# A change to a kernel

A Trainium2 kernel in raw Bass. Each change is traced through the code before it is run; then its result is given, and at the end why.

## The inputs

The reference program's inputs, by name, type and shape:

~~~text
x: float32 [12500, 32]
src: int32 [200000]
dst: int32 [200000]
edge_attr3_2x32: float32 [200000, 2, 32]
edge_attr_4: float32 [200000, 4]
edge_attr_8: float32 [200000, 8]
L0_gnn_W1: float32 [32, 32]
L0_gnn_b1: float32 [32]
L0_gnn_W2s: float32 [32, 64]
L0_gnn_b2s: float32 [64]
L0_gnn_W2d: float32 [32, 64]
L0_gnn_b2d: float32 [64]
L0_gnn_attn: float32 [1, 2, 32]
L2_gnn_W1: float32 [8, 64]
L2_gnn_b1: float32 [64]
L2_gnn_W2: float32 [64, 64]
L2_gnn_b2: float32 [64]
L2_gnn_W3: float32 [64, 256]
L2_gnn_b3: float32 [256]
L2_gnn_Ws: float32 [8, 8]
L2_gnn_Wv: float32 [8, 8]
L3_gnn_w: float32 [4, 32, 32]
L3_gnn_fc_w: float32 [1, 64]
L3_gnn_fc_b: float32 [1]
L3_gnn_bias: float32 [32]
~~~

## The kernel

This version passes the check below. Parts that the changes do not touch are left out, as marked.

~~~python
import concourse.bass as bass
from concourse import mybir
from contextlib import ExitStack
F32 = mybir.dt.float32
I32 = mybir.dt.int32
BF16 = mybir.dt.bfloat16
ALU = mybir.AluOpType
ACT = mybir.ActivationFunctionType
AX = mybir.AxisListType
NODES, REAL_EDGES, FEAT = 12500, 200000, 32
EP = 128
EDGES = EP * 1568
COLS = EDGES // EP
CH = 16
# ... lines 15 to 19 left out
NP = 128
# ... lines 21 to 23 left out
GR = 4
# ... lines 25 to 31 left out
class Chain:
# ... lines 33 to 37 left out
    def mark(self, ins):
        self.link(ins)
        return self.n
    def until(self, n):
        self.eng.wait_ge(self.sem, n)
# ... lines 43 to 52 left out
class Kernel:
# ... lines 54 to 66 left out
    def own(self, name):
        self.owned += 1
        return self.stack.enter_context(self.nc.semaphore(f"{name}_{self.owned}"))
# ... lines 70 to 90 left out
    def wait(self, eng, who, *needs):
        ticking = False
        values = [value if isinstance(value, int) else eng.to_reg(value) for value in needs[1::2]]
        for sem, value in zip(needs[0::2], values):
            if isinstance(value, int):
                if value > 0:
                    eng.wait_ge(sem, value)
            else:
                eng.wait_ge(sem, value)
                ticking = True
        if ticking:
            eng.sem_inc(self.sem("tick_" + who), 1)
# ... lines 103 to 114 left out
def cols(t):
    return bass.ds(t * CH, CH)
def cols2(i):
    return bass.ds(i * (2 * CH), 2 * CH)
def build(nc, A, out):
    top = ExitStack()
    with top:
        K = Kernel(nc, top)
# ... lines 123 to 126 left out
        def sb(stack, name, shape, dt=F32):
            return stack.enter_context(nc.sbuf_tensor(once(name), shape, dt))
        def ps(stack, name, shape, dt=F32):
            return stack.enter_context(nc.psum_tensor(once(name), shape, dt))
# ... lines 131 to 137 left out
        before = sb(top, "before", [128, 128])
# ... lines 139 to 183 left out
        with ExitStack() as st:
# ... lines 185 to 188 left out
            chain_v, chain_p = K.sem("chain_v"), K.sem("chain_p")
# ... lines 190 to 230 left out
        class EdgeMasks:
# ... lines 232 to 237 left out
            def scratch(self, st, ends=None, rows=None, key=None):
# ... lines 239 to 248 left out
                self.rows = ps(st, "rows", [128, 2, 512]) if rows is None else rows
# ... lines 250 to 299 left out
        def node_stage(begin, finish, n_out=FEAT, operand=None, weights=None, gather=None, normal=None, then=None, stores=None, place=None, exps=None, mend=None):
# ... lines 301 to 306 left out
            with ExitStack() as st:
# ... lines 308 to 315 left out
                for n, (_, _, outs) in enumerate(products):
                    spread_w.append(None if wide else sb(st, f"spread_w{n}", [128, 4 * outs]))
                    turned_ps.append(ps(st, f"turned_ps{n}", [128, most, 128]))
                    turned.append(sb(st, f"turned{n}", [128, most, 128]))
                    prod.append(ps(st, f"prod{n}", [NP, -(-SET * outs // 512) * 512]))
# ... lines 321 to 326 left out
                if mend is not None:
# ... lines 328 to 332 left out
                    turn = ps(st, "turn", [FEAT, EP])
                    back = ps(st, "back", [EP, FEAT])
                    rest = [ps(st, f"rest{g}", [NP, SET, FEAT]) for g in range(2)]
                    tails_in, tails_turned, carried, carries_back, carries_spread, rest_made = (K.sem(n) for n in (
                        "tails_in", "tails_turned", "carried", "carries_back", "carries_spread", "rest_made"))
                spread_in, zeroed, begun, varied, rooted, renewed, done, stored, chain_v = (K.sem(n) for n in (
                    "spread_in", "zeroed", "begun", "varied", "rooted", "renewed", "done", "stored0", "chain_v"))
# ... lines 340 to 377 left out
                def _(pe):
# ... lines 379 to 386 left out
                    for g, at in enumerate(sets):
# ... lines 388 to 393 left out
                        for n, (source, w, outs) in enumerate(products):
# ... lines 395 to 398 left out
                            for q, (b, m) in enumerate(pieces):
                                piece = source[:, at.start + b, :] if wide else source[:, at.start + b:at.start + b + m, :].rearrange("p b f -> p (b f)")
                                last = nc.tensor.transpose(turned_ps[n][0:128 if wide else m * FEAT, q, :], piece, ident[:, :])
                            last.then_inc(n_turned[n], 1)
# ... lines 403 to 405 left out
                            for q, (b, m) in enumerate(pieces):
                                k = 128 if wide else m * FEAT
                                last = nc.tensor.matmul(prod[n][:, b * outs:(b + m) * outs], turned[n][0:k, q, :],
                                                        w if wide else spread_w[n][0:k, 0:m * outs], start=True, stop=True)
                            last.then_inc(n_prod[n], 1)
                @block.scalar
                def _(act):
# ... lines 413 to 416 left out
                    def copy(n, g):
                        act.wait_ge(n_turned[n], g + 1)
                        if g:
                            act.wait_ge(n_prod[n], g)
                        pieces = pieces_of(sets[g])
                        full = [q for q, (b, m) in enumerate(pieces) if wide or m == 4]
                        if len(full) < len(pieces):
                            part = pieces[-1][1] * FEAT
                            nc.scalar.copy(turned[n][0:part, len(full), :], turned_ps[n][0:part, len(full), :])
                        nc.scalar.copy(turned[n][:, 0:len(full), :], turned_ps[n][:, 0:len(full), :]).then_inc(n_copied[n], 1)
                    for g in range(SETS):
# ... lines 428 to 431 left out
                        if weights is not None:
                            copy(0, g)
                        if normal == "after":
                            root(g)
                        if then:
                            copy(1, g)
                @block.vector
                def _(dve):
                    c = Chain(dve, chain_v)
# ... lines 441 to 503 left out
        class ListSums:
            def __init__(self, st, width, tables, beside):
                self.width, self.tables, self.beside = width, [edge_rows(table) for table in tables], beside
                held = ps(st, "fresh", [EP, -(-width * (CH + 1) // 512) * 512])
# ... lines 508 to 526 left out
            def store(self, act, t, k, i):
                K.wait(act, "act", self.scanned, t + 1, self.stored[k], i * 16)
                nc.scalar.copy(self.rows[:, k, :, self.width:], self.beside[k]).then_inc(self.tops_copied, 1)
                nc.scalar.copy(self.rows[:, k, :, 0:self.width], self.run[k][:, :, 1:CH + 1].rearrange("p f c -> p c f")).then_inc(self.copied, 1)
                K.wait(act, "act", self.copied, t + 1)
                act.dma_start(self.tables[k][:, cols(i), :], self.rows[:, k, :, :]).then_inc(self.stored[k], 16)
# ... lines 533 to 535 left out
        class RowSums:
            def __init__(self, st, table, buffers=1):
                self.table, self.buffers = edge_rows(table), buffers
                fresh = [ps(st, f"fresh{k}", [EP, FEAT, CH]) for k in range(buffers)]
# ... lines 540 to 548 left out
            def start(self):
                for k in range(2):
                    last = nc.vector.memset(self.keep[k][:, :, 0], 0.0)
                return [last, nc.vector.memset(self.run[1][:, :, CH - 1], 0.0)]
            def mask(self, act, t, k):
                K.wait(act, "act", self.scanned, t - 1)
                flags = by_dst.cont[:, bass.ds(t * CH + 1, CH - 1)].unsqueeze(1).to_broadcast([EP, FEAT, CH - 1])
                nc.scalar.copy(self.keep[k][:, :, 1:CH], flags).then_inc(self.kept, 1)
            def carry(self, c, t, k):
                return c.mark(nc.vector.tensor_tensor(self.so_far[:, :], self.run[1 - k][:, :, CH - 1],
                                                      by_dst.cont[:, bass.ds(t * CH, 1)].to_broadcast([EP, FEAT]), ALU.mult))
            def begin(self, c, k):
                return c.mark(nc.vector.tensor_tensor(self.fresh[k][:, :, 0], self.fresh[k][:, :, 0], self.so_far[:, :], ALU.add))
# ... lines 562 to 568 left out
            def store(self, act, t, k, i):
# ... lines 570 to 573 left out
                nc.scalar.copy(self.rows[:, k * CH:(k + 1) * CH, :], self.run[k][:, :, :].rearrange("p f c -> p c f")).then_inc(self.copied, 1)
# ... lines 575 to 579 left out
        class Spread:
            def __init__(self, st, width, table, masks, psum=False, init=None):
# ... lines 582 to 585 left out
                if psum:
                    held = ps(st, "sheld", [EP, -(-width * (CH + 1) // 512) * 512])
# ... lines 588 to 595 left out
                self.laid, self.spread = K.sem("spread_laid"), K.sem("spread_done")
# ... lines 597 to 605 left out
            def start(self):
                for k in range(2):
                    last = nc.vector.memset(self.keep[k][:, :, 0], 0.0)
                first = self.fresh[0][:, :, 0] if self.psum else self.run[1][:, :, CH]
                return [last, nc.vector.tensor_copy(first, self.init[:, :])]
            def load(self, eng, who, p):
                K.wait(eng, who, self.laid, 2 * p)
                eng.dma_start(self.raw[:, :, :], self.table[:, cols2(p), :]).then_inc(self.raw_in, 16)
            def lay(self, act, t, k, i):
                K.wait(act, "act", self.spread, t - 1)
                flags = self.masks.cont[:, cols(t)].unsqueeze(1).to_broadcast([EP, self.width, CH])
                nc.scalar.copy(self.keep[k][:, :, 1:CH + 1], flags)
# ... lines 618 to 621 left out
                nc.scalar.copy(self.fresh[k][:, :, 1:CH + 1], self.raw[:, k * CH:(k + 1) * CH, :].rearrange("p c f -> p f c")).then_inc(self.laid, 1)
            def scan(self, dve, c, t, k):
                if not self.psum:
                    c.step(nc.vector.tensor_copy(self.fresh[k][:, :, 0], self.run[1 - k][:, :, CH]))
                K.wait(dve, "dve", self.laid, t + 1)
# ... lines 627 to 632 left out
        class SegmentSoftmax:
            def __init__(self, st, e, n_heads, floor):
# ... lines 635 to 645 left out
                self.turn = ps(st, "turn", [n_heads, 2, 512])
                self.back = ps(st, "back", [EP, 2, 512])
# ... lines 648 to 711 left out
        class Starts:
            def __init__(self, st, banks, lists):
                self.counts, self.block_tot, self.start_of, self.end_f = (sb(st, name, [NP, NB]) for name in (
                    "counts", "block_tot", "start_of", "end_f"))
                self.cnt_ps = [ps(banks, f"cnt_ps{n}", [NP, 512])[:, 0:NB] for n in range(lists)]
                sum_ps = ps(banks, "sum_ps", [NP, 512])
# ... lines 718 to 726 left out
            def prefix(self, dve, c, n, first, last, has, base, edges):
# ... lines 728 to 737 left out
                c.link(nc.vector.tensor_copy(last[:, :], end_f[:, :]))
# ... lines 739 to 749 left out
        class Ranks:
            def __init__(self, st, which, chunks, iota, then=None, after=None):
# ... lines 752 to 762 left out
                turn_bank = ps(st, "turn_bank", [NP, 512])
                self.turn_ps = turn_bank[:, 0:GR * 64].bitcast(BF16).rearrange("p (g e) -> p g e", g=GR)
                self.place_ps = turn_bank[:, 384:384 + NB]
                self.own_ps = ps(st, "own_ps", [EP, GR, EP])
                self.cross_ps = ps(st, "cross_ps", [EP, 2, 512])
                self.rank_ps = [ps(st, f"rank_ps{k}", [EP, GR, NB]) for k in range(2)]
# ... lines 769 to 776 left out
            def turn(self, pe, n, k, q):
                K.wait(pe, "pe", self.turned_sb, n, self.place_out, n)
                for g in range(GR):
                    last = nc.tensor.transpose(self.turn_ps[:, g, 0:EP], self.hot_lo[k][:, q * GR + g, :], identb[0:EP, 0:EP])
                last.then_inc(self.turned, 1)
            def rank(self, pe, n, k, q):
                s = q % 2
                K.wait(pe, "pe", self.selected, GR * (n - 1), self.copied_same, n + 1)
                for b in range(GR):
# ... lines 786 to 790 left out
                    last = nc.tensor.matmul(o, self.own_same[s][:, b, :], self.hot_hi[k][:, q * GR + b, :], start=False, stop=True)
                last.then_inc(self.ranked, 1)
# ... lines 793 to 796 left out
            def group(self, pe, r, k, q, last_chunk):
# ... lines 798 to 810 left out
                for a in range(GR - 1):
                    bank, at = self.cross(a, a + 1)
                    later = hot_tb[:, a + 1:GR, :].rearrange("p c e -> p (c e)")
                    last = nc.tensor.matmul(self.cross_ps[:, bank, at:at + (GR - 1 - a) * EP], hot_tb[:, a, :], later, start=True, stop=True)
                last.then_inc(self.samed, 1)
# ... lines 816 to 820 left out
                for g in range(GR):
                    last = nc.tensor.matmul(self.place_ps, self.hot_lo[k][:, q * GR + g, :], self.hot_hi[k][:, q * GR + g, :],
                                            start=False, stop=g == GR - 1)
                last.then_inc(self.placed, 1)
# ... lines 825 to 830 left out
            def take_turned(self, act, n, q):
                K.wait(act, "act", self.turned, n + 1, self.ranked, n - (GROUPS - 1))
                nc.scalar.copy(self.hot_tb[q][:, :, :], self.turn_ps[:, :, 0:EP])
                nc.scalar.copy(self.hot_t[q][:, :, :], self.turn_ps[:, :, 0:EP]).then_inc(self.turned_sb, 1)
            def begin_act(self, act):
                nc.scalar.copy(self.place_sb[0][:, :], base_src[self.which][:, :]).then_inc(self.place_out, 1)
                self.take_turned(act, 0, 0)
            def count_on(self, act, r, k, q, last_chunk):
# ... lines 839 to 843 left out
                nc.scalar.copy(self.cross_same[s][:, :, :], self.cross_ps[:, :, 0:3 * EP]).then_inc(self.copied_same, 1)
                K.wait(act, "act", self.placed, n + 1, self.ranked, n - (GROUPS - 2))
                turning = self.after is not None and n + 1 == self.after * GROUPS
                nc.scalar.copy(self.place_sb[(q + 1) % GROUPS][:, :], base_src[self.then][:, :] if turning else self.place_ps).then_inc(self.place_out, 1)
# ... lines 848 to 850 left out
            def compare(self, lo, hi, t, k, done):
                nc.vector.tensor_tensor(self.hot_lo[k][:, :, :], self.iota[:, 0:128].unsqueeze(1).to_broadcast([EP, CH, 128]),
                                        lo[:, cols(t)].unsqueeze(2).to_broadcast([EP, CH, 128]), ALU.is_equal)
                nc.vector.tensor_tensor(self.hot_hi[k][:, :, :], self.iota[:, 0:NB].unsqueeze(1).to_broadcast([EP, CH, NB]),
                                        hi[:, cols(t)].unsqueeze(2).to_broadcast([EP, CH, NB]), ALU.is_equal).then_inc(done, 1)
# ... lines 856 to 866 left out
        w_agg = sb(top, "w1", [FEAT, FEAT])
        b_agg = sb(top, "b1", [NP, FEAT])
# ... lines 869 to 884 left out
        with ExitStack() as st:
            w, bias = w_first, b_first
            f_s = sb(st, "f_s", [NP, NB, 64])
            def project(c, at, product):
                for half, f in enumerate((f_s, f_d)):
                    side = slice(64 * half, 64 * half + 64)
                    c.link(nc.vector.tensor_tensor(f[:, at, :], product[:, :, side], bias[:, side].unsqueeze(1).to_broadcast([NP, blocks(at), 64]), ALU.add))
# ... lines 892 to 896 left out
        with ExitStack() as st:
# ... lines 898 to 900 left out
            with ExitStack() as time:
# ... lines 902 to 904 left out
                iota_ps = ps(time, "iota_ps", [EP, 512])
                with ExitStack() as banks:
                    N = Starts(time, banks, 2)
                    edge_ps = ps(banks, "edge_ps", [128, 2, 512])
                by_dst.scratch(time, dst_ends, edge_ps, alpha[:, 0, :])
                R = Ranks(time, PTRS, chunks_of(PTRS, 0, PAIRS), iota_ps)
            with ExitStack() as time:
                en_back = [sb(time, f"en_back{s}", [EP, 2 * CH, 64]) for s in range(2)]
                zw = ps(time, "zw", [EP, CH, 64])
                fifth = sb(time, "fifth", [EP, CH, 64])
                r_ps = ps(time, "r_ps", [EP, CH, 64])
                y_top = ps(time, "y_top", [EP, 512])[:, 0:CH * HEADS0].rearrange("p (c h) -> p c h", h=HEADS0)
# ... lines 917 to 920 left out
            gathered = [K.own(f"gathered{k}") for k in range(2)]
# ... lines 922 to 924 left out
            cleared, added, tilted, scored, hots, counted, chain_v, loaded, posed_ahead, brought, multiplied, lowered, base_kept = (
                K.sem(n) for n in ("cleared", "added", "tilted", "scored", "hots", "counted", "chain_v", "loaded", "posed_ahead",
# ... lines 927 to 933 left out
            def _(sp):
                sp.dma_start(attn[:, :], on_all(A["L0_gnn_attn"].rearrange("a h f -> (a h f)"), EP)).then_inc(loaded, 16)
                by_dst.load(sp)
                def body(p, s):
                    K.wait(sp, "sp", gathered[s], p * (BOTH // 2) + (BOTH // 2 if s else BOTH), stored, 16 * p)
# ... lines 939 to 942 left out
            def _(pool):
                def body(p, s):
                    K.wait(pool, "pool", stored, 16 * (p - 1))
                    for g in range(2 * CH):
                        if g % 8 == 0:
                            keep_step(p, g // 4)
                        pool.indirect_dma_start(en[s][:, g, :], None, tab_s0,
                                                bass.IndirectOffsetOnAxis(ap=src_i[:, p * 2 * CH + g:p * 2 * CH + g + 1], axis=0)).then_inc(gathered[s], 16)
# ... lines 951 to 969 left out
            def _(act):
# ... lines 971 to 977 left out
                def lay_rows(t, i, s, k):
                    K.wait(act, "act", rows_in, max(2 * 16, 16 * i + 16) if isinstance(i, int) else 16 * i + 16, multiplied, t)
                    nc.scalar.copy(r_ps[:, :, :], r_in[s][:, k * CH:(k + 1) * CH, :]).then_inc(brought, 1)
# ... lines 981 to 997 left out
                nc.scalar.copy(base_src[PTRS][:, :], R.place_sb[0][:, :]).then_inc(base_kept, 1)
# ... lines 999 to 1032 left out
            def _(pe):
                by_dst.turn(pe)
                def count(n, t, k):
                    K.wait(pe, "pe", hots, t + 1)
                    for g in range(CH):
                        last = nc.tensor.matmul(N.cnt_ps[n], R.hot_lo[k][:, g, :], R.hot_hi[k][:, g, :], start=False, stop=False)
                    last.then_inc(counted, 1)
# ... lines 1040 to 1057 left out
            def _(dve):
                c = Chain(dve, chain_v)
# ... lines 1060 to 1086 left out
                def keep(r, k):
                    c.link(nc.vector.tensor_copy(ends_ahead[:, cols(r)], dst_i[:, cols(R.chunk(r))]))
                    K.wait(dve, "dve", R.selected, (r + 1) * CH)
                    c.step(nc.vector.tensor_copy(pos_ahead[:, cols(r)], R.pos[k][:, :]))
# ... lines 1091 to 1112 left out
                def body(i, s):
                    for k in range(2):
# ... lines 1115 to 1120 left out
                        K.wait(dve, "dve", brought, t + 1)
# ... lines 1122 to 1125 left out
                        topped = c.mark(nc.vector.tensor_reduce(y_top, y_heads, AX.X, ALU.max))
                        K.wait(dve, "dve", tilted, t + 1)
                        sloped = c.mark(nc.vector.tensor_tensor(zw[:, :, :], zw[:, :, :], fifth[:, :, :], ALU.max))
                        c.until(topped)
                        nc.vector.tensor_tensor(y_heads, y_heads, y_top.unsqueeze(3).to_broadcast([EP, CH, HEADS0, FEAT]), ALU.subtract).then_inc(lowered, 1)
                        c.until(sloped)
                        weighted = c.mark(nc.vector.tensor_tensor(zw[:, :, :], zw[:, :, :], attn[:, :].unsqueeze(1).to_broadcast([EP, CH, 64]), ALU.mult))
                        c.until(weighted)
                        nc.vector.tensor_reduce(alpha[:, :, cols(t)].rearrange("p h c -> p c h"),
# ... lines 1135 to 1142 left out
        with ExitStack() as st:
            y_in = [sb(st, f"y{s}", [EP, 2 * CH, 64]) for s in range(2)]
            ZS = 4
            z = [sb(st, f"z{n}", [EP, CH, 64]) for n in range(ZS)]
            total = sb(st, "total", [EP, CH, HEADS0])
            small_ps = ps(st, "small_ps", [EP, 512])
# ... lines 1149 to 1152 left out
            S = RowSums(st, sums, buffers=2)
# ... lines 1154 to 1157 left out
            weighted, exped, divided, added, chain_v = (
                K.sem(n) for n in ("weighted", "exped", "divided", "heads_added", "chain_v"))
# ... lines 1160 to 1172 left out
            def _(pool):
                to_send = (AHEAD - SENT) * CH
                sent_by = lambda t: SENT * CH + t * to_send // (2 * PAIRS)
                def weigh(t, p, s, k):
# ... lines 1177 to 1179 left out
                    at = alpha[:, :, cols(t)].rearrange("p h c -> p c h").unsqueeze(3).to_broadcast([EP, CH, HEADS0, FEAT])
# ... lines 1181 to 1189 left out
            def _(pe):
                def add_heads(t, k):
                    K.wait(pe, "pe", divided, t + 1, S.scanned, t - 1)
                    for n in range(HEADS0):
                        last = nc.tensor.matmul(S.message(k), ident[0:EP, 0:EP], z[t % ZS][:, :, n * FEAT:(n + 1) * FEAT].rearrange("p c f -> p f c"),
                                                start=n == 0, stop=first_chunk(t) and n == HEADS0 - 1)
                    if not first_chunk(t):
                        K.wait(pe, "pe", brought_on, t)
                        last = nc.tensor.matmul(S.message(k)[:, :, 0], ident[0:EP, 0:EP], so_far[k][:, :], start=False, stop=True)
                    last.then_inc(added, 1)
# ... lines 1200 to 1226 left out
            def _(dve):
                c = Chain(dve, chain_v)
# ... lines 1229 to 1274 left out
        with ExitStack() as st:
            w, bias = w_agg, b_agg
            def begin(c, at):
                c.link(nc.vector.tensor_tensor(x[:, at, :], x[:, at, :], bias[:, :].unsqueeze(1).to_broadcast([NP, blocks(at), FEAT]), ALU.add))
# ... lines 1279 to 1283 left out
        def gather_rows(st):
            rows = [sb(st, f"hs{k}", [EP, CH, FEAT]) for k in range(2)]
            gathered = [K.own(f"gathered{k}") for k in range(2)]
            def gather(pool, t, k, keep_step):
                for g in range(CH):
                    if g and g % 4 == 0:
                        keep_step(g // 4)
                    pool.indirect_dma_start(rows[k][:, g, :], None, tab_h,
                                            bass.IndirectOffsetOnAxis(ap=src_i[:, t * CH + g:t * CH + g + 1], axis=0)).then_inc(gathered[k], 16)
            return rows, gathered, gather
        MUL, HID, TPW = 8, 64, 256
        weights = ExitStack()
        w1 = sb(weights, "w1_pairs", [128, CH // 2, 128])
        w2 = sb(weights, "w2_pair", [128, 128])
        w3 = sb(weights, "w3_pair", [128, 2, MUL, 4, MUL])
        b1 = sb(weights, "b1_pair", [128, 1])
        b2 = sb(weights, "b2_pair", [128, 1])
# ... lines 1301 to 1305 left out
        with ExitStack() as st:
            rows, gathered, gather = gather_rows(st)
            S = RowSums(st, sums)
            iota_ps = ps(st, "iota_ps", [EP, 512])[:, 0:128]
            with ExitStack() as banks:
                N = Starts(st, banks, 1)
            LATE_CHUNKS = PAIRS - AHEAD
            R = Ranks(st, PTRS, chunks_of(PTRS, AHEAD, PAIRS) + chunks_of(ROWS, 0, PAIRS), iota_ps, then=ROWS, after=LATE_CHUNKS)
# ... lines 1314 to 1318 left out
            b3_turned = sb(st, "b3_turned", [1, MUL, 4, MUL])
# ... lines 1320 to 1327 left out
            laid, chain_v = K.sem("laid"), K.sem("chain_v")
            block = st.enter_context(nc.Block())
            small = [(w1[n * MUL:(n + 1) * MUL, n // 2, (n % 2) * HID:(n % 2 + 1) * HID], A["L2_gnn_W1"]) for n in range(CH)]
            for o in range(2):
                at = slice(o * HID, (o + 1) * HID)
                small += [(w2[at, at], A["L2_gnn_W2"]), (w3_in[at, o, :], A["L2_gnn_W3"]),
                          (b1[at, :], A["L2_gnn_b1"].unsqueeze(1)), (b2[at, :], A["L2_gnn_b2"].unsqueeze(1))]
            small += [(w3h[:, :, :], A["L3_gnn_w"].rearrange("h f o -> f h o")),
                      (fc[:, :, :].rearrange("p s o -> p (s o)"), on_all(A["L3_gnn_fc_w"][0, :], FEAT)),
                      (fcb[:, :], on_all(A["L3_gnn_fc_b"])), (own_w[0:MUL, 0:MUL], A["L2_gnn_Ws"])]
            for u in range(MUL):
                for m in range(3):
                    at = MUL + 3 * u + m
                    small.append((own_w[at:at + 1, MUL + m:FEAT:3], A["L2_gnn_Wv"][u:u + 1, :]))
# ... lines 1342 to 1358 left out
            def _(pe):
                def count(t, k):
                    K.wait(pe, "pe", hots, t + 1)
                    for g in range(CH):
                        last = nc.tensor.matmul(N.cnt_ps[0], R.hot_lo[k][:, g, :], R.hot_hi[k][:, g, :], start=False, stop=False)
                    last.then_inc(counted, 1)
# ... lines 1365 to 1374 left out
            def _(pool):
                for t in range(2 * PAIRS):
# ... lines 1377 to 1381 left out
                    K.wait(pool, "pool", laid, t - 1)
                    gather(pool, t, t % 2, keep_step)
            @block.scalar
            def _(act):
                for t in range(2 * PAIRS):
# ... lines 1387 to 1394 left out
                    K.wait(act, "act", gathered[k], p * (16 * CH) + 16 * CH, S.scanned, t)
                    nc.scalar.copy(S.message(k), rows[k][:, :, :].rearrange("p c f -> p f c")).then_inc(laid, 1)
# ... lines 1397 to 1399 left out
            def _(dve):
                c = Chain(dve, chain_v)
                for ins in S.start():
                    c.link(ins)
                for w in (w1[:, :, :], w2[:, :], w3_in[:, :, :], own_w[:, :]):
# ... lines 1405 to 1407 left out
                for n in range(4):
                    c.link(nc.vector.tensor_scalar(b3_turned[:, :, n, :], b3[:, n * 64:(n + 1) * 64].rearrange("p (u w) -> p w u", w=MUL),
# ... lines 1410 to 1419 left out
                for n in range(4):
                    c.link(nc.vector.tensor_scalar(w3[:, :, :, n, :], w3_in[:, :, n * 64:(n + 1) * 64].rearrange("p o (u w) -> p o w u", w=MUL),
# ... lines 1422 to 1426 left out
                c.link(nc.vector.tensor_copy(iota_ps, iota_row[0:EP, :]))
                c.link(nc.vector.tensor_scalar(a_src[:, :, HEADS3], node_of[:, :], 1.0, None, ALU.add))
                c.restart()
                R.start()
                def keep(r, k):
                    K.wait(dve, "dve", R.selected, (r + 1) * CH)
                    kept = pos_late[:, cols(r)] if r < LATE_CHUNKS else pos_even[:, cols(r - LATE_CHUNKS)]
                    c.step(nc.vector.tensor_copy(kept, R.pos[k][:, :]))
                def add_up(t, k):
                    S.carry(c, t, k)
                    K.wait(dve, "dve", laid, t + 1)
                    c.join()
                    c.until(S.begin(c, k))
                    S.scan(dve, t, k)
                    c.restart()
                def count(n):
                    K.wait(dve, "dve", counted, n - 1)
                    R.compare(lo_s, hi_s, 2 * n + ROWS, n % 2, hots)
                def ranks(r, k):
                    if r:
                        for q in range(2, GROUPS):
                            R.pick(dve, r * GROUPS - GROUPS + q, 1 - k, q)
                        keep(r - 1, 1 - k)
                    if r < RANKED - 1:
                        R.hot(dve, r + 1, 1 - k)
                    for q in range(2):
                        R.pick(dve, r * GROUPS + q, k, q)
                for t in range(MID):
                    for n in counts_at[t]:
                        count(n)
                    add_up(t, t % 2)
                dve.wait_ge(counted, PAIRS + 1)
                N.prefix(dve, c, 0, first_src[ROWS], last_src[ROWS], has_src[ROWS], base_src[ROWS], HALF)
                R.hot(dve, 0, 0)
                for t in range(MID, 2 * PAIRS):
                    r = t - MID
                    if r < RANKED:
                        ranks(r, r % 2)
                    elif r == RANKED:
                        for q in range(2, GROUPS):
                            R.pick(dve, (RANKED - 1) * GROUPS + q, (RANKED - 1) % 2, q)
                        keep(RANKED - 1, (RANKED - 1) % 2)
                    add_up(t, t % 2)
        K.recycle()
        def begin(c, at):
            c.step(nc.vector.tensor_tensor(agg[:, at, :], agg[:, at, :], of_set(has_dst[:, at]), ALU.mult))
            c.link(nc.vector.tensor_tensor(x[:, at, :], x[:, at, :], agg[:, at, :], ALU.add))
        node_stage(begin, None, gather=[(sums, last_dst, agg)], mend=sums, normal="after", stores=table_of_h)
        with ExitStack() as st:
            rows, gathered, gather = gather_rows(st)
            S = RowSums(st, sums)
            radial_t = [sb(st, f"radial_t{s}", [128, 2, EP]) for s in range(2)]
            sh = sb(st, "sh", [EP, COLS, 4])
            x1 = sb(st, "x1", [128, 2, 4 * EP])
            x2 = [sb(st, f"x2_{k}", [128, 2, 4 * EP]) for k in range(2)]
            hv1 = sb(st, "hv1", [EP, CH, MUL, 3])
            zz = [sb(st, f"zz{k}", [EP, CH, 3, MUL]) for k in range(2)]
            zv = [sb(st, f"zv{k}", [EP, CH, 3, MUL]) for k in range(2)]
# ... lines 1485 to 1494 stand in the diff
                K.sem(n) for n in ("hid", "acted", "tpw", "taken", "chain_v", "chain_odd", "messaged",
                                   "laid", "copied_hs", "prepared", "sh_in"))
            block = st.enter_context(nc.Block())
            layer1_at = lambda t, a: 4 * t + a
            layer2_at = lambda t, a: 4 * t + 2 + a
            w3_cols = w3[:, :, :, :, :].rearrange("p o w n u -> p (o w n u)")
            b3_cols = b3_rows[:, :, :].rearrange("p o n -> p (o n)")
            @block.sync
            def _(sp):
                def body(i, s):
                    K.wait(sp, "sp", hid, layer1_at(2 * i - 3, 1) + 1)
                    sp.dma_start(radial_t[s][:, :, :], A["edge_attr_8"][2 * i:2 * i + 2, :, :].rearrange("k q p -> q k p")).then_inc(radial_in[s], 16)
                    if i == 1:
                        sp.dma_start(sh[:, :, :], edge_rows(A["edge_attr_4"])).then_inc(sh_in, 16)
                turns(body)
            @block.gpsimd
            def _(pool):
                for t in range(2 * PAIRS):
                    K.wait(pool, "pool", copied_hs, t - 1, prepared, t - 1)
                    gather(pool, t, t % 2, lambda quarter: K.wait(pool, "pool", tpw, 4 * (t - 2) + quarter))
            @block.tensor
# ... lines 1516 to 1529 stand in the diff
                        K.wait(pe, "pe", acted, layer2_at(t, a) + 1, taken, 4 * t + q - 1)
                    else:
                        K.wait(pe, "pe", taken, 4 * t + q - 1)
                    for j in range(2):
                        b = (q % 2) * 2 + j
                        o = tp_ps[q % 2][:, j, :]
                        nc.tensor.matmul(o, x2[k][:, a, b * EP:(b + 1) * EP], w3_cols, start=True, stop=False)
                        last = nc.tensor.matmul(o, ones_b[:, :], b3_cols, start=False, stop=True)
                    last.then_inc(tpw, 1)
                for a in range(2):
                    hidden1(0, a)
                for a in range(2):
                    hidden2(0, a)
                for a in range(2):
                    hidden1(1, a)
                def body(i):
                    for k in range(2):
                        t = 2 * i + k
                        for q in range(4):
                            products(t, k, q)
                            if q < 2 and t + 1 < 2 * PAIRS:
                                hidden2(t + 1, q)
                            if q >= 2 and t + 2 < 2 * PAIRS:
                                hidden1(t + 2, q - 2)
                pairs(body)
            @block.scalar
            def _(act):
                def layer1(t):
# ... lines 1558 to 1569 stand in the diff
                def lay(t, k):
                    K.wait(act, "act", messaged, t + 1, S.scanned, t)
                    nc.scalar.copy(S.message(k), msg[k][:, :, :].rearrange("p c f -> p f c")).then_inc(laid, 1)
                layer1(0)
                layer2(0, 0)
                layer1(1)
                copy_hs(0, 0, 0)
                S.mask(act, 0, 0)
                def body(i):
                    for k in range(2):
                        t = 2 * i + k
                        more = t + 1 < 2 * PAIRS
                        if t:
                            lay(t - 1, 1 - k)
                        if more:
                            layer2(t + 1, 1 - k)
                            S.mask(act, t + 1, 1 - k)
                        if t:
                            S.store(act, t - 1, 1 - k, i - 1 + k)
                        if more:
                            copy_hs(t + 1, 1 - k, i + k)
                        if t + 2 < 2 * PAIRS:
                            layer1(t + 2)
                pairs(body)
                lay(2 * PAIRS - 1, 1)
                S.store(act, 2 * PAIRS - 1, 1, PAIRS - 1)
                S.finish(act)
            @block.vector
            def _(dve):
                chains = [Chain(dve, chain_v), Chain(dve, chain_odd)]
                for ins in S.start():
# ... lines 1601 to 1612 stand in the diff
                    c.until(multiplied)
                    c.link(nc.vector.tensor_reduce(zz[k][:, :, 1, :], hv1[:, :, :, :], AX.X, ALU.add))
                    nc.vector.tensor_tensor(zz[k][:, :, 0, :], hs, sh0.to_broadcast([EP, CH, MUL]), ALU.mult).then_inc(prepared, 1)
                dve.wait_ge(sh_in, 16)
                prepare(chains[1], 0, 0, 0)
                def body(i):
                    for k in range(2):
                        t = 2 * i + k
                        c, last_c = chains[k], chains[1 - k]
                        more = not known_ge(t, 2 * PAIRS - 1)
                        def total(q, done):
                            c.until(done)
                            K.wait(dve, "dve", taken, 4 * t + q + 1)
                            four = slice(4 * q, 4 * q + 4)
                            a, b = prod_a[q % 2], prod_b[q % 2]
                            c.link(nc.vector.tensor_reduce(msg[k][:, four, 0:MUL], a[:, :, :, 0:2 * MUL], AX.X, ALU.add))
                            c.link(nc.vector.tensor_reduce(res_p[:, four, :], a[:, :, :, 2 * MUL:3 * MUL], AX.X, ALU.add))
                            return c.mark(nc.vector.tensor_reduce(res_q[:, four, :].rearrange("p c n -> p (c n)"),
                                                                  b[:, :, :, :].rearrange("p n i u -> p (n i) u"), AX.X, ALU.add))
                        made, summed = {}, {}
                        K.wait(dve, "dve", prepared, t + 1, copied_hs, t + 1)
                        last_c.join()
                        for q in range(4):
                            K.wait(dve, "dve", tpw, 4 * t + q + 1)
                            four = slice(4 * q, 4 * q + 4)
                            wts = tp_ps[q % 2][:, :, :].rearrange("p j (o w n) -> p (j o) w n", o=2, w=MUL)
                            if q >= 2:
                                c.until(summed[q - 2])
                            made[q] = c.mark(nc.vector.tensor_tensor(
                                prod_a[q % 2][:, :, :, :], wts[:, :, :, 0:3 * MUL],
                                zz[k][:, four, :, :].rearrange("p c n u -> p c (n u)").unsqueeze(2).to_broadcast([EP, 4, MUL, 3 * MUL]), ALU.mult))
                            nc.vector.tensor_tensor(
                                prod_b[q % 2][:, :, :, :],
                                wts[:, :, :, 3 * MUL:].rearrange("p c w u -> p (c w) u").unsqueeze(2).to_broadcast([EP, 4 * MUL, 3, MUL]),
                                zv[k][:, four, :, :].rearrange("p c i u -> p c (i u)").unsqueeze(2).to_broadcast([EP, 4, MUL, 3 * MUL]),
                                ALU.mult).then_inc(taken, 1)
                            if q == 1:
                                last_c.restart()
                                if not first_chunk(t):
                                    K.wait(dve, "dve", laid, t)
                                    c.until(S.begin(c, 1 - k))
                                    S.scan(dve, t - 1, 1 - k, settle=False)
                            if q == 0:
                                K.wait(dve, "dve", laid, t - 1)
                            else:
                                summed[q - 1] = total(q - 1, made[q - 1])
                        summed[3] = total(3, made[3])
                        c.until(summed[3])
                        crossed = c.mark(nc.vector.tensor_tensor(cross[:, :, :, :], res_p[:, :, :].unsqueeze(3).to_broadcast([EP, CH, MUL, 3]), sh1(t), ALU.mult))
                        K.wait(dve, "dve", S.scanned, t)
                        S.carry(c, t, k)
                        c.until(crossed)
                        nc.vector.tensor_tensor(msg[k][:, :, MUL:FEAT], cross[:, :, :, :].rearrange("p c w i -> p c (w i)"),
                                                res_q[:, :, :], ALU.add).then_inc(messaged, 1)
                        if more:
                            prepare(c, t + 1, 1 - k, i + k)
                pairs(body)
                dve.wait_ge(laid, 2 * PAIRS)
                c = chains[1]
                c.until(S.begin(c, 1))
                S.scan(dve, 2 * PAIRS - 1, 1)
        K.recycle()
        with ExitStack() as st:
            h3 = sb(st, "h3", [NP, NB, FEAT + HEADS3])
            def begin(c, at):
                c.step(nc.vector.tensor_tensor(agg[:, at, :], agg[:, at, :], of_set(has_dst[:, at]), ALU.mult))
                c.link(nc.vector.scalar_tensor_tensor(x[:, at, :], agg[:, at, :], 1.0 / 16, x[:, at, :], ALU.mult, ALU.add))
            def finish(c, at, product):
                c.step(nc.vector.scalar_tensor_tensor(x[:, at, :], product, MUL ** -0.5, x[:, at, :], ALU.mult, ALU.add))
# ... lines 1682 to 1692 left out
        def mend_attention(w_out, b_out):
            wide = FEAT + 1
            heads = [wide, HEADS3, EP]
            with ExitStack() as st:
# ... lines 1697 to 1706 left out
                turn = [ps(st, f"turn{n}", [wide, 2, HEADS3, 128]) for n in range(LISTS)]
                back = [ps(st, f"back{n}", [EP, 2, 512]) for n in range(LISTS)]
                arranged, turned, shifted, exped, scanned, backed, mended, chain_v = (K.sem(n) for n in (
                    "arranged", "turned", "shifted", "exped", "scanned", "backed", "mended", "chain_v"))
# ... lines 1711 to 1721 left out
                def _(pe):
                    for n in range(LISTS):
                        pe.wait_ge(arranged, n + 1)
                        for m in range(2):
                            for j in range(HEADS3):
                                last = nc.tensor.transpose(turn[n][:, m, j, 0:EP], both[n][:, m, j, :], ident[0:EP, 0:EP])
                        last.then_inc(turned, 1)
                    for n in range(LISTS):
                        pe.wait_ge(scanned, n + 1)
                        for m, row in enumerate((carry[n], carry_top[n])):
                            for j in range(HEADS3):
                                last = nc.tensor.transpose(back[n][:, m, j * 64:j * 64 + wide], row[:, j, 0:EP], ident[0:wide, 0:wide])
                        last.then_inc(backed, 1)
# ... lines 1735 to 1743 left out
                def _(dve):
                    c = Chain(dve, chain_v)
# ... lines 1746 to 1811 left out
        with ExitStack() as st:
# ... lines 1813 to 1826 left out
            with ExitStack() as time:
# ... lines 1828 to 1841 left out
                count_up = ps(time, "count_up", [EP, 1024])[:, 0:HCOLS]
                late_ps = ps(time, "late_ps", [EP, 1024])[:, 0:HCOLS]
                bank = ps(time, "bank", [128, 512])
                through = bank[:, :].rearrange("p (n e) -> p n e", n=2 * LISTS)
                keys_ps = ps(time, "keys_ps", [128, 512])
                tail_t, key_back = keys_ps[0:LISTS, 0:EP], keys_ps[0:EP, 256:256 + LISTS]
            weight = [ps(st, f"weight{k}", [EP, 512])[:, 0:HEADS3 * CH].rearrange("p (h c) -> p h c", h=HEADS3) for k in range(LISTS)]
            S = ListSums(st, ATT_SUMS, sums3, [most[k][:, :, 1:CH + 1].rearrange("p h c -> p c h") for k in range(LISTS)])
            gathered = [K.own(f"gathered{s}") for s in range(2)]
# ... lines 1851 to 1855 left out
            (taken, masked, shifted, exped, scored, used, turned, started, keyed, diags, tails_out, tails_turned, firsts,
             firsts_back, throughs, chain_v) = (K.sem(n) for n in (
                "rows_taken", "masked", "shifted", "exped", "scored", "used", "turned", "started", "keyed", "diags", "tails_out",
                "tails_turned", "firsts", "firsts_back", "throughs", "chain_v"))
# ... lines 1860 to 1866 left out
            def _(sp):
# ... lines 1868 to 1878 left out
                def body(i, s):
                    K.wait(sp, "sp", turned, 2 * i - 3, scored_list[ROWS], i - 1)
                    sp.dma_start(rows[ROWS][s][:, :, :], edge_rows(rows_src)[:, cols(i), :]).then_inc(rows_in[s], 16)
                turns(body)
            @block.gpsimd
            def _(pool):
# ... lines 1885 to 1889 left out
                def send(p, s):
                    K.wait(pool, "pool", taken, p + 1)
# ... lines 1892 to 1899 left out
                def body(i, s):
                    K.wait(pool, "pool", turned, 2 * i - 3 + PTRS if i > 1 else 0, scored_list[PTRS], i - 1)
                    for g in range(CH):
                        pool.indirect_dma_start(rows[PTRS][s][:, g, :], None, tab_h3,
                                                bass.IndirectOffsetOnAxis(ap=ptr[:, i * CH + g:i * CH + g + 1], axis=0)).then_inc(gathered[s], 16)
# ... lines 1905 to 1907 left out
            def _(pe):
# ... lines 1909 to 1920 left out
                for n in range(2 * LISTS):
                    last = nc.tensor.matmul(through[:, n, :], ones[0:EP, :], diag[:, n, :], start=True, stop=True)
                last.then_inc(throughs, 1)
                late(late_by(MASKS), LATE)
            @block.scalar
            def _(act):
                def spread(p, s):
                    H.lay(act, 2 * p, 0, p)
                    K.wait(act, "act", H.spread, 2 * p + 1, sent_rows[s], p * (8 * CH) - s * (8 * CH))
                    nc.scalar.copy(pos2[s][:, :], pos_even[:, cols(p)])
                    nc.scalar.copy(out_rows[s][:, :, :], H.rows(0)).then_inc(taken, 1)
# ... lines 1932 to 1934 left out
                def mask(i, k):
                    K.wait(act, "act", shifted, 2 * i + k - 1)
                    nc.scalar.copy(no_cont_h[k][:, :, 1:CH + 1],
                                   no_cont[k][:, cols(i)].unsqueeze(1).to_broadcast([EP, HEADS3, CH])).then_inc(masked, 1)
                def body(i, s):
                    for k in range(LISTS):
                        t = 2 * i + k
                        if k == PTRS:
                            K.wait(act, "act", gathered[s], i * (8 * CH) + (16 - 8 * s) * CH, used, t - 1)
                        else:
                            K.wait(act, "act", rows_in[s], i * 8 + (16 - 8 * s), used, t - 1)
                        nc.scalar.copy(turned_rows[k][:, :, :], rows[k][s][:, :, 0:FEAT].rearrange("p c f -> p f c")).then_inc(turned, 1)
# ... lines 1947 to 1953 left out
                        nc.scalar.copy(S.keep[k][:, 0:ATT, 1:CH + 1].rearrange("p (h f) c -> p h f c", h=HEADS3),
# ... lines 1955 to 1962 left out
            def _(dve):
                c = Chain(dve, chain_v)
# ... lines 1965 to 1983 left out
                def spread(p, s):
                    for k in range(2):
                        H.scan(dve, c, 2 * p + k, k)
                        if k == 0:
                            K.wait(dve, "dve", taken, p + 1)
# ... lines 1989 to 2046 left out
                def scores(i, s, k):
                    t = 2 * i + k
                    if k == PTRS:
                        K.wait(dve, "dve", gathered[s], i * (8 * CH) + (16 - 8 * s) * CH)
# ... lines 2051 to 2054 left out
                    c.step(nc.vector.tensor_tensor(score_in[:, :, :], own_e[k][:, :, cols(i)],
# ... lines 2056 to 2064 left out
                def body(i, s):
                    for k in range(LISTS):
# ... lines 2067 to 2079 left out
                        c.until(multiplied)
# ... lines 2081 to 2087 left out
        with ExitStack() as st:
            w = sb(st, "w_out", [ATT, FEAT])
            bias = sb(st, "b_out", [NP, FEAT])
            mend_attention(w[:, :], bias[:, :])
# ... lines 2092 to 2099 left out
            def begin(c, at):
# ... lines 2101 to 2106 left out
                c.link(nc.vector.tensor_tensor(x[:, at, :], x[:, at, :], bias[:, :].unsqueeze(1).to_broadcast([NP, n, FEAT]), ALU.add))
# ... lines 2108 to 2173 left out
~~~

## The check

Each version is built for the chip and then run in the instruction-level simulator with its race detector on. The run must end, and the outputs must be finite and agree with the reference within bounds. A version can fail by a data race, a semaphore race, a deadlock, NaN or inf, wrong values, a read of memory that it has not written, or a refusal by the build. The simulator fills memory that was never written with NaN and refuses most reads of bytes that still belong to an earlier tile. The race detector takes semaphore waits and drains, with what follows from them, as order. Queue order serves between TensorE's matmuls and transposes, except in the row-tile case below; on another engine it does not order a compute instruction's write after an earlier compute instruction's read, whatever the distance. It also counts as data races, when nothing orders them, two engines on one PSUM bank and 32-partition quadrant, reads included; two matmuls from different row tiles of one tiling mode into one bank and quadrant; and two Pool instructions in which different Q7 cores both read or both write the same 16 partitions, the cores being counted from each operand's start partition. A wait on an engine's compute instruction covers its earlier compute instructions. Most reads of SBUF or PSUM bytes last written under another tensor's name are refused, padding included.

## Change 1, to the kernel above

~~~diff
--- before.py
+++ after.py
@@ -1485,10 +1485,14 @@
             prod_a = [sb(st, f"prod_a{k}", [EP, 4, MUL, 3 * MUL]) for k in range(2)]
             prod_b = [sb(st, f"prod_b{k}", [EP, 4 * MUL, 3, MUL]) for k in range(2)]
             res_p = sb(st, "res_p", [EP, CH, MUL])
-            res_q = sb(st, "res_q", [EP, CH, 3 * MUL])
             cross = sb(st, "cross", [EP, CH, MUL, 3])
             msg = [sb(st, f"msg{k}", [EP, CH, FEAT]) for k in range(2)]
-            hid_ps = ps(st, "hid_ps", [128, 3, 512])
+            HID_BANKS = 2
+            hid_ps = ps(st, "hid_ps", [128, HID_BANKS, 512])
+            beside = ps(st, "beside", [EP, 512])
+            SH_SIZE = 4 * CH
+            sh_ps = [beside[:, k * SH_SIZE:(k + 1) * SH_SIZE].rearrange("p (c n) -> p c n", n=4) for k in range(2)]
+            res_q = beside[:, 2 * SH_SIZE:2 * SH_SIZE + CH * 3 * MUL].rearrange("p (c n) -> p c n", n=3 * MUL)
             tp_ps = [ps(st, f"tp_ps{k}", [EP, 2, 512]) for k in range(2)]
             radial_in = [K.sem(f"radial_in{s}") for s in range(2)]
             (hid, acted, tpw, taken, chain_v, chain_odd, messaged, laid, copied_hs, prepared, sh_in) = (
@@ -1516,14 +1520,14 @@
             def _(pe):
                 def hidden1(t, a):
                     u, i = layer1_at(t, a), t // 2
-                    K.wait(pe, "pe", radial_in[i % 2], 16 * (i // 2) + 16, acted, u - 2)
+                    K.wait(pe, "pe", radial_in[i % 2], 16 * (i // 2) + 16, acted, u - HID_BANKS + 1)
                     for b in range(4):
-                        last = nc.tensor.matmul(hid_ps[:, u % 3, b * EP:(b + 1) * EP], w1[:, a * 4 + b, :], radial_t[i % 2][:, t % 2, :], start=True, stop=True)
+                        last = nc.tensor.matmul(hid_ps[:, u % HID_BANKS, b * EP:(b + 1) * EP], w1[:, a * 4 + b, :], radial_t[i % 2][:, t % 2, :], start=True, stop=True)
                     last.then_inc(hid, 1)
                 def hidden2(t, a):
                     u = layer2_at(t, a)
                     K.wait(pe, "pe", acted, layer1_at(t, a) + 1)
-                    nc.tensor.matmul(hid_ps[:, u % 3, 0:4 * EP], w2[:, :], x1[:, a, :], start=True, stop=True).then_inc(hid, 1)
+                    nc.tensor.matmul(hid_ps[:, u % HID_BANKS, 0:4 * EP], w2[:, :], x1[:, a, :], start=True, stop=True).then_inc(hid, 1)
                 def products(t, k, q):
                     a = q // 2
                     if q % 2 == 0:
@@ -1558,12 +1562,12 @@
                     for a in range(2):
                         u = layer1_at(t, a)
                         K.wait(act, "act", hid, u + 1)
-                        nc.scalar.activation(x1[:, a, :], hid_ps[:, u % 3, 0:4 * EP], ACT.Silu, bias=b1[:, 0:1]).then_inc(acted, 1)
+                        nc.scalar.activation(x1[:, a, :], hid_ps[:, u % HID_BANKS, 0:4 * EP], ACT.Silu, bias=b1[:, 0:1]).then_inc(acted, 1)
                 def layer2(t, k):
                     for a in range(2):
                         u = layer2_at(t, a)
                         K.wait(act, "act", hid, u + 1, tpw, 4 * (t - 1))
-                        nc.scalar.activation(x2[k][:, a, :], hid_ps[:, u % 3, 0:4 * EP], ACT.Silu, bias=b2[:, 0:1]).then_inc(acted, 1)
+                        nc.scalar.activation(x2[k][:, a, :], hid_ps[:, u % HID_BANKS, 0:4 * EP], ACT.Silu, bias=b2[:, 0:1]).then_inc(acted, 1)
                 def copy_hs(t, k, i):
                     K.wait(act, "act", gathered[k], (i + 1) * (16 * CH), taken, 4 * (t - 1))
                     nc.scalar.copy(zz[k][:, :, 2, :], rows[k][:, :, 0:MUL]).then_inc(copied_hs, 1)
@@ -1601,12 +1605,14 @@
                     chains[1].link(ins)
                 chains[1].restart()
                 def sh1(t):
-                    return sh[:, cols(t), 1:4].unsqueeze(2).to_broadcast([EP, CH, MUL, 3])
+                    return sh_ps[t % 2][:, :, 1:4].unsqueeze(2).to_broadcast([EP, CH, MUL, 3])
                 def prepare(c, t, k, i):
+                    brought = c.mark(nc.vector.tensor_copy(sh_ps[t % 2], sh[:, cols(t), :]))
                     K.wait(dve, "dve", gathered[k], (i + 1) * (16 * CH))
+                    c.until(brought)
                     hs = rows[k][:, :, 0:MUL]
                     hv = rows[k][:, :, MUL:FEAT].rearrange("p c (u i) -> p c u i", i=3)
-                    sh0 = sh[:, cols(t), 0:1]
+                    sh0 = sh_ps[t % 2][:, :, 0:1]
                     multiplied = c.mark(nc.vector.tensor_tensor(hv1[:, :, :, :], hv, sh1(t), ALU.mult))
                     c.link(nc.vector.tensor_tensor(zv[k][:, :, :, :], hv.rearrange("p c u i -> p c i u"),
                                                    sh0.unsqueeze(3).to_broadcast([EP, CH, 3, MUL]), ALU.mult))
~~~

### Trace

1. The diff in order.
- Allocation: `res_q` leaves SBUF. `hid_ps` goes from 3 banks to `HID_BANKS = 2`. A new PSUM tensor `beside` [EP, 512] holds two `sh_ps` slots and `res_q`.
- `hidden1`: the wait becomes `acted, u - HID_BANKS + 1`, and the bank index becomes `u % HID_BANKS`.
- `hidden2`: only the bank index changes.
- `layer1`, `layer2`: only the bank read changes.
- `sh1` and `sh0`: they read `sh_ps[t % 2]` instead of `sh`.
- `prepare`: an added `tensor_copy` from `sh` into `sh_ps[t % 2]`, marked on the chain, with `c.until(brought)` before its readers.

2. PSUM space. Before: `fresh0` of `RowSums` is 32*16 = 512 fp32, one bank; `hid_ps` 3; `tp_ps` 2*2 = 4. That is 8. After: 1 + 2 + 1 + 4 = 8. Inside `beside`, `SH_SIZE` is 64, so the slots are columns 0:64 and 64:128, and `res_q` is 128 to 128 + 16*24 = 512. It ends exactly at the bank's end. SBUF falls by 1536 bytes per partition.

3. Does two-bank rotation let PE overwrite a bank that ACT still reads? Bank u % 2 was last used by u-2, whose ACT read makes `acted` equal u-1. `hidden1` waits u - 2 + 1 = u-1. `hidden2` with u = 4t+2+a waits `layer1_at(t, a) + 1` = 4t+a+1, which is also u-1. By number: u=2 waits 1, u=3 waits 2, u=4 waits 3, u=5 waits 4, u=6 waits 5, u=7 waits 6, u=8 waits 7. Each is exactly the release of the previous user. For u=0 and u=1 the values are -1 and 0, which `if value > 0` skips, and nothing used those banks yet in this stage. ACT meanwhile reads the other bank at most. Closed by the wait in each function.

4. Does the stronger `hidden1` wait close a cycle? Start: PE issues u=0..5 and ACT runs `layer1(0)`, `layer2(0, 0)`, `layer1(1)` in that same u order; `layer2(0, 0)` has `tpw` at -4. u=4 needs acted 3 from `layer2(0)` a=0, whose hid 3 was issued earlier. No cycle.
   At t=0, `hidden1(2, 0)` has u=8 and needs acted 7, the a=0 half of `layer2(1, 1)`. ACT reaches that after `copy_hs(0, 0, 0)` and a mask; it needs hid 7 (u=6, issued after product q=0) and `tpw` 0. It proceeds. u=9 needs acted 8, which needs hid 8 from u=7, issued after product q=1.

5. Middle trip, t=50. `hidden1(52, 0)` has u=208 and needs acted 207, from `layer2(51)` a=0. ACT does `lay(49, ...)` first, needing messaged 50 and scanned 49. DVE posts messaged 50 at the end of chunk 49, and PE has already passed product q=2 of chunk 50, which waits taken 201: one product multiplication of chunk 50, later on DVE than messaged 50. `layer2(51)` then needs hid 207 and tpw 200, both already issued. u=209 needs acted 208, hence hid 208, issued before q=2. DVE's own wait `laid, 50` in chunk 50 is served by that `lay(49, ...)`, which depends on none of the blocked PE work. Is `S.mask` or `S.store` in the path? They come after `layer2` in ACT order, so they do not hold acted 207 or 208. Last trips: t=96 has no `hidden1`, and t=97 neither kind. No cycle found.

6. Is `sh_ps[t % 2]` a legal Python index? `pairs(body)` itself is in a left-out part. The PE body is run by the same `pairs` and already indexes lists with `radial_t[i % 2]`, while ACT tests `if t:`; these show integer indices there. `pairs` receives only the body, so the DVE body gets the same kind of index.

7. Operands. The Trainium skill's PSUM page lets VectorE read PSUM and write 4-byte dtypes, but the second of two PSUM tensor inputs reads as zeros. Each use:
- `hv1`: `hv` SBUF, `sh1` PSUM.
- `zv` and `zz`: rows in SBUF, `sh0` PSUM.
- `cross`: `res_p` SBUF, `sh1` PSUM.
- `msg`: `cross` SBUF, `res_q` PSUM.
- The `res_q` reduction reads SBUF `b`.
One PSUM input at most, all fp32. The views keep the former shapes, and merging "(c n)" of `res_q` is contiguous.

8. Can two engines meet in the `beside` bank? The users are `prepare`, `total`, `cross` and `msg`, all under `block.vector`. The PE targets are `hid_ps` and `tp_ps`; ACT reads `hid_ps` and writes `S.message`. None names `beside`. No bank conflict.

9. Write before read for `sh_ps`. `dve.wait_ge(sh_in, 16)` precedes the first `prepare`, so the copy's source has landed. The copy covers all 64 columns of its slot, and `c.until(brought)` stands before `hv1`, `zv` and `zz[...0...]`. The VectorE page warns that the pipeline drain does not make a same-engine read after write safe; here an actual semaphore wait does it. `cross` of chunk t reads the slot filled in chunk t-1, also after that wait.

10. Is the overwrite ordered after old reads? In chunk t, `prepare(c, t + 1, ...)` writes slot (t+1)%2, last read by chunk t-1: its `prepare` readers in chunk t-2 and its `cross` in chunk t-1. Chunk t-1 executes `c.until(crossed)` before `msg`, and a wait on a compute instruction covers the earlier compute instructions on that engine. For t=1: slot 0 is rewritten for chunk 2 after chunk 0's `crossed` wait. For t=50: slot 1 is rewritten after chunk 49's. For t=0, slot 1 is fresh. The last write is t+1=97 during chunk 96. A single slot would collide; two do not.

11. `res_q` reuse. Chunk t's `msg` reads it; chunk t+1's first `total` waits `taken, 4*(t+1) + 1`, an increment by a DVE instruction after that `msg`, so the read is covered. Within a chunk, `c.until(summed[3])` precedes `cross` and `msg`. This order never depended on the memory kind.

12. Does the extra mark upset the two chains? The internals of `link`, `join` and `restart` are left out. `mark` returns the running `self.n`, so `brought` gets its own number and the later `multiplied` a higher one. The counts are taken at run of the builder, with no constant fixed to the old number. The next chunk's `last_c.join()` comes before `last_c.restart()`, as for the other marks of `prepare`. DVE is the only engine shown on these semaphores.

13. Weighing. The riskiest accesses are the rewrite of a two-slot `sh_ps`, closed by `c.until(crossed)` one chunk earlier, and the two-bank `hid_ps`, closed by `acted >= u-1` in both PE functions. Space is exactly eight banks, no instruction has two PSUM inputs, and no cycle appears. What remains open is only the unseen chain and loop helpers. The forecast is that the version passes.

Verdict before the run: it passes the check (chance of passing: 92 in 100).

### Result

The version passed the check. It also gave the right result on a Trainium2 chip.

## Why change 1 passed

A near version failed with a data race:

~~~text
PsumBankConflict: PSUM bank conflict (core 0): DVE READ(beside) and the earlier Activation WRITE(beside) both use PSUM bank 3, partitions 0-31, and nothing orders them: the earlier instruction is Activation instruction #3407 and engine DVE is only synchronized with Activation instructions through #3404.
Prior Instruction I-57634 : ACT TensorCopy out=[dt.float32@beside_set+64:[[512, 128], [1, 64]]] in=[dt.float32@sh_set+64:[[6272, 128], [1, 64]]]  update:S[sh_brought_s100]++1
[cut]
~~~

From that version to this one (the hunks that bear on the fault; 2 others are left out):

~~~diff
--- before.py
+++ after.py
@@ -1575,11 +1575,7 @@
                     K.wait(act, "act", messaged, t + 1, S.scanned, t)
                     nc.scalar.copy(S.message(k), msg[k][:, :, :].rearrange("p c f -> p f c")).then_inc(laid, 1)
-                def bring_sh(t):
-                    nc.scalar.copy(sh_ps[t % 2], sh[:, cols(t), :]).then_inc(sh_brought, 1)
                 layer1(0)
                 layer2(0, 0)
                 layer1(1)
-                act.wait_ge(sh_in, 16)
-                bring_sh(0)
                 copy_hs(0, 0, 0)
                 S.mask(act, 0, 0)
@@ -1591,5 +1587,4 @@
                             lay(t - 1, 1 - k)
                         if more:
-                            bring_sh(t + 1)
                             layer2(t + 1, 1 - k)
                             S.mask(act, t + 1, 1 - k)
@@ -1613,5 +1608,7 @@
                     return sh_ps[t % 2][:, :, 1:4].unsqueeze(2).to_broadcast([EP, CH, MUL, 3])
                 def prepare(c, t, k, i):
-                    K.wait(dve, "dve", gathered[k], (i + 1) * (16 * CH), sh_brought, t + 1)
+                    brought = c.mark(nc.vector.tensor_copy(sh_ps[t % 2], sh[:, cols(t), :]))
+                    K.wait(dve, "dve", gathered[k], (i + 1) * (16 * CH))
+                    c.until(brought)
                     hs = rows[k][:, :, 0:MUL]
                     hv = rows[k][:, :, MUL:FEAT].rearrange("p c (u i) -> p c u i", i=3)
~~~

It could most easily have broken in the single bank of `beside`. It holds both `sh_ps` slots and `res_q`, and DVE reads and writes it in every chunk. The rule comes from the check and the message: two engines unordered on one bank and 32-partition quadrant race, even at disjoint columns. The PSUM page agrees that a different address in the same bank and quadrant still collides.

The passing line is `brought = c.mark(nc.vector.tensor_copy(sh_ps[t % 2], sh[:, cols(t), :]))`. It makes DVE the filler, so only DVE is printed touching `beside`, and `c.until(brought)` orders fill before read.

In the near version ACT filled the slots by `bring_sh`. The blamed write lands at `beside_set+64` from `sh_set+64`, so it is `bring_sh(t + 1)` at t=0, filling slot 1. After `bring_sh(0)` come the copy in `copy_hs`, the one in `S.mask`, then this write: three later, matching #3404 to #3407. The message, cut as shown, does not print the read instruction; likely it is a reader of `sh_ps[0]` in chunk 0's `prepare`, which waited only for `sh_brought` 1. Two slots separate columns, not the bank.

The trace in hindsight. The forecast was right. Step 8 decided it: "None names `beside`" of the PE and ACT lines, which is the property the near version lacked.

Step 10 has a false aside: "A single slot would collide; two do not." Chunk t runs `c.until(crossed)` before `prepare(c, t + 1, ...)`, and that wait covers `cross` and the earlier DVE readers, so by the printed lines one slot would be ordered too (not run). Step 13 therefore ranks the slot rewrite too high; sharing the bank was the greater risk.

Step 5 says of `S.mask` and `S.store` that "They come after `layer2` in ACT order", which holds only within one trip. The trip before, t=49, runs `S.mask(act, 50, ...)` and `S.store(act, 48, ...)` ahead of `layer2(51)` on ACT. The mask waits `scanned` 49, which `lay(49, ...)` needs as well, so it adds no cycle; the waits of `S.store` are left out of the print, and there only the pass shows that no deadlock arose.

Steps 6 and 12 rested on left-out lines, the `pairs` helper and the chain internals. The pass settles both doubts for this build, and the eight-bank total of step 2.

To carry over. When small operands are moved into a shared PSUM bank, list every engine that reads or writes any column of it and, where two engines touch the same 32-partition quadrant, require order between them (waits or drains, with what follows from them); separate column slots do not prevent a bank conflict.
